# A change to a kernel

A Trainium2 kernel in Tile for eight cores. Each change is traced through the code before it is run; then its result is given, and at the end why.

## The inputs

From the reference program:

~~~python
kernel_name = 'mk_seq_preln_d1_jaxref_r4_aba6a8'
~~~

The reference program's inputs, by name, type and shape, before any split over the cores:

~~~text
L0_attn_x: bfloat16 [8, 1024, 256]
L0_attn_gamma: bfloat16 [256]
L0_attn_Wq: bfloat16 [256, 1024]
L0_attn_Wkv: bfloat16 [256, 2048]
L0_attn_W_bilinear: bfloat16 [16, 64, 64]
L0_attn_Wo: bfloat16 [1024, 256]
L0_ffn_ln1_g: bfloat16 [256]
L0_ffn_ln1_b: bfloat16 [256]
L0_ffn_w1: bfloat16 [1024, 256]
L0_ffn_b1: bfloat16 [1024]
L0_ffn_ln2_g: bfloat16 [1024]
L0_ffn_ln2_b: bfloat16 [1024]
L0_ffn_w2: bfloat16 [256, 1024]
L0_ffn_b2: bfloat16 [256]
~~~

## The kernel

This version passes the check below.

~~~python
import numpy as np
import concourse.bass as bass
import concourse.tile as tile
from concourse import mybir
FP32 = mybir.dt.float32
FP16 = mybir.dt.float16
BF16 = mybir.dt.bfloat16
ACT = mybir.ActivationFunctionType
ALU = mybir.AluOpType
AX = mybir.AxisListType
N = 1024
DIM = 256
NT = 8
NP = 8
EPS = 1e-5
def input_shard_spec():
    return {"L0_attn_x": (("core_a", "core_b", "hbm"), None, None)}
def _tables():
    d = 64
    theta = (1.0 / np.float32(10000.0) ** (np.arange(0, d, 2, dtype=np.float32) / np.float32(d))).astype(np.float32)
    fr = np.arange(N, dtype=np.float32)[:, None] * theta[None, :]
    emb = np.concatenate([fr, fr], axis=-1).astype(np.float32)
    c, s = np.cos(emb).T, np.sin(emb).T
    idx = np.arange(64)
    sgn = np.where(idx % 2 == 0, -1.0, 1.0)[:, None]
    cos2 = np.concatenate([c, c], 0)
    sin_signed = np.concatenate([s * sgn] * 2, 0)
    sin_partner = np.concatenate([s[idx ^ 1] * -sgn] * 2, 0)
    perm = (np.arange(128)[None, :] * 8 + np.arange(8)[:, None]).reshape(-1)
    tab = np.stack([cos2, sin_signed, sin_partner], 1)[:, :, perm].astype(np.float16)
    return tab
def kernel(tc, ins, outs):
    nc = tc.nc
    I = {k[3:]: v[tuple(slice(None) for _ in v.shape)] for k, v in ins.items()}
    out = outs[0]
    tab_np = _tables()
    tab_d = nc.inline_tensor(tab_np, name="rope_tab")
    eye_d = nc.inline_tensor(np.eye(128, dtype=np.float16), name="eye16")
    from contextlib import ExitStack
    with ExitStack() as st:
        cp = st.enter_context(tc.sbuf_pool(name="const", bufs=1))
        wp = st.enter_context(tc.sbuf_pool(name="work", bufs=2))
        dp = st.enter_context(tc.tile_pool(name="dram", bufs=1, space=bass.MemoryType.DRAM))
        psS = st.enter_context(tc.psum_pool(name="psS", bufs=3))
        psM = st.enter_context(tc.psum_pool(name="psM", bufs=2))
        evacs = []
        def late(f, *a, **k):
            evacs.append(lambda: f(*a, **k))
        evacs_v = []
        def late_v(f, *a, **k):
            evacs_v.append(lambda: f(*a, **k))
        def flush_v():
            for f in evacs_v:
                f()
            evacs_v.clear()
        def flush(both=True):
            if both:
                flush_v()
            for f in evacs:
                f()
            evacs.clear()
        qlive = set()
        qforce = [False]
        held = [0]
        used = [0]
        def mtile(shape, dt=FP32):
            return psM.tile(shape, dt, name="m", tag="m")
        ET = mybir.EngineType
        st.enter_context(tc.manual_schedule(engines={ET.PE, ET.DVE, ET.Activation, ET.Pool, ET.SP}))
        x_sb = cp.tile([128, NT, DIM], BF16, name="x_sb")
        xv = I["attn_x"][0].rearrange("(p t) d -> p t d", p=128)
        wq = cp.tile([128, 2, 1024], BF16, name="wq")
        wkv = cp.tile([128, 2, 2048], BF16, name="wkv")
        wkv_v = I["attn_Wkv"].rearrange("(c p) n -> p c n", p=128)
        ident = cp.tile([128, 128], FP16, name="ident")
        identb = cp.tile([128, 128], BF16, name="identb")
        vecs = cp.tile([128, 6, 2], BF16, name="vecs")
        tab = cp.tile([128, 3, 1024], FP16, name="tab")
        bd = cp.tile([128, NP, 128], BF16, name="bd")
        bdp = cp.tile([128, NP, 128], BF16, name="bdp")
        wo = cp.tile([128, 8, DIM], BF16, name="wo")
        b1f = cp.tile([128, 8], FP32, name="b1f")
        hv = cp.tile([128, 3, 8], BF16, name="hv")
        b2bc = cp.tile([128, DIM], BF16, name="b2bc")
        wt = wp.tile([128, 2, 8, DIM], BF16, name="g", tag="g", bufs=1)
        wz = wp.tile([128, 2, 8, DIM], BF16, name="gq", tag="gq", bufs=1)
        w1t = wt[:, 0].rearrange("p a b -> p (a b)")
        w2t = wt[:, 1].rearrange("p a b -> p (a b)")
        neg = wz[:, 0].rearrange("p a b -> p (a b)")
        nc.sync.dma_start(out=x_sb[:, 0:4], in_=xv[:, 0:4])
        nc.scalar.dma_start(out=x_sb[:, 4:8], in_=xv[:, 4:8])
        nc.gpsimd.dma_start(out=ident[:], in_=eye_d[:, :])
        nc.vector.memset(bd[:], 0.0)
        nc.vector.memset(bdp[:], 0.0)
        nc.gpsimd.dma_start(out=vecs[:, 0, :], in_=I["attn_gamma"].rearrange("(c p) -> p c", p=128), allow_slow_non_contiguous=True)
        nc.sync.dma_start(out=wkv[:, :, 0:1024], in_=wkv_v[:, :, 0:1024])
        nc.scalar.dma_start(out=wq[:], in_=I["attn_Wq"].rearrange("(c p) n -> p c n", p=128))
        nc.sync.dma_start(out=tab[:], in_=tab_d[:, :, :])
        W = I["attn_W_bilinear"]
        for par in range(2):
            o = 64 * par
            wv_ = W[par::2].rearrange("q d e -> d q e")
            (nc.sync if par else nc.scalar).dma_start(out=bd[o:o + 64, :, o:o + 64], in_=wv_)
            (nc.sync if par else nc.scalar).dma_start(out=bdp[o:o + 64:2, :, o:o + 64], in_=wv_[1::2])
            (nc.sync if par else nc.scalar).dma_start(out=bdp[o + 1:o + 64:2, :, o:o + 64], in_=wv_[0::2])
        def late_loads():
            nc.sync.dma_start_transpose(out=w1t.rearrange("p (a b) -> p a b", a=2), in_=I["ffn_w1"])
            nc.sync.dma_start_transpose(out=wt[:, 1], in_=I["ffn_w2"])
        def late_loads2():
            nc.gpsimd.dma_start(out=wkv[:, :, 1024:2048], in_=wkv_v[:, :, 1024:2048])
            nc.gpsimd.dma_start(out=hv[:, 1, :], in_=I["ffn_ln2_g"].rearrange("(c p) -> p c", p=128), allow_slow_non_contiguous=True)
            nc.gpsimd.dma_start(out=hv[:, 2, :], in_=I["ffn_ln2_b"].rearrange("(c p) -> p c", p=128), allow_slow_non_contiguous=True)
            nc.gpsimd.dma_start(out=vecs[:, 1, :], in_=I["ffn_ln1_g"].rearrange("(c p) -> p c", p=128), allow_slow_non_contiguous=True)
            nc.gpsimd.dma_start(out=vecs[:, 2, :], in_=I["ffn_ln1_b"].rearrange("(c p) -> p c", p=128), allow_slow_non_contiguous=True)
            nc.gpsimd.dma_start(out=hv[:, 0, :], in_=I["ffn_b1"].rearrange("(c p) -> p c", p=128), allow_slow_non_contiguous=True)
            nc.gpsimd.dma_start(out=b2bc[:], in_=I["ffn_b2"].partition_broadcast(128))
            nc.gpsimd.dma_start(out=wo[:], in_=I["attn_Wo"].rearrange("(c p) n -> p c n", p=128))
        st6 = cp.tile([128, NT, 6], FP32, name="st6")
        mv = cp.tile([128, NT, 2], FP32, name="mv")
        rr = cp.tile([128, NT], FP32, name="rr")
        xnT = cp.tile([128, 2, N], FP16, name="xnT")
        xh = cp.tile([128, NT, DIM], FP16, name="xh")
        gam = cp.tile([128, 2], FP32, name="gam")
        nc.gpsimd.tensor_copy(out=identb[:], in_=ident[:])
        mhalf = cp.tile([128, NT], FP32, name="mhalf")
        nc.gpsimd.memset(mhalf[:], -0.5)
        nc.gpsimd.tensor_copy(out=gam[:], in_=vecs[:, 0, :])
        def double_rstd(r, var, n):
            nc.gpsimd.tensor_scalar(out=r, in0=var, scalar1=1.0 + EPS, scalar2=EPS * EPS, op0=ALU.mult, op1=ALU.add)
            nc.gpsimd.tensor_tensor(out=r, in0=r, in1=mhalf[:, 0:n], op=ALU.pow)
        for h in range(2):
            for t in range(4 * h, 4 * h + 4):
                nc.vector.bn_stats(out=st6[:, t, :], in_=x_sb[:, t, :])
                nc.vector.bn_aggr(out=mv[:, t, :], in_=st6[:, t, :])
            double_rstd(rr[:, 4 * h:4 * h + 4], mv[:, 4 * h:4 * h + 4, 1], 4)
        for h in range(2):
            for t in range(4 * h, 4 * h + 4):
                nc.vector.tensor_scalar(out=xh[:, t, :], in0=x_sb[:, t, :], scalar1=mv[:, t, 0:1],
                                        scalar2=rr[:, t:t + 1], op0=ALU.subtract, op1=ALU.mult)
            for c in range(2):
                pt = mtile([128, 512], FP16)
                for i in range(4):
                    t = 4 * h + i
                    nc.tensor.transpose(out=pt[:, i * 128:(i + 1) * 128], in_=xh[:, t, c * 128:(c + 1) * 128], identity=ident[:])
                if c == 0:
                    nc.vector.tensor_scalar(out=xnT[:, c, h * 512:(h + 1) * 512], in0=pt[:], scalar1=gam[:, c:c + 1], scalar2=None, op0=ALU.mult)
                else:
                    nc.scalar.activation(out=xnT[:, c, h * 512:(h + 1) * 512], in_=pt[:], func=ACT.Copy, scale=gam[:, c:c + 1])
        kt = cp.tile([128, NP, N], FP16, name="kt")
        va = cp.tile([128, NT, 16, 65], FP16, name="va")
        qzt = cp.tile([128, NP, 2, 512], FP16, name="qz")
        qz = [qzt[:, p] for p in range(NP)]
        nc.gpsimd.memset(qzt[64:128, :, 0, :], 0.0)
        nc.gpsimd.memset(qzt[0:64, :, 1, :], 0.0)
        nc.gpsimd.memset(va[:, :, :, 64:65], 1.0)
        def g_k(p):
            kraw = wp.tile([128, N], FP16, name="kraw")
            for j in range(2):
                while held[0] or used[0]:
                    yield
                ps = mtile([128, 512])
                used[0] = 1
                for c in range(2):
                    nc.tensor.matmul(ps[:], wkv[:, c, p * 128:(p + 1) * 128], xnT[:, c, j * 512:(j + 1) * 512], start=c == 0, stop=c == 1)
                late(nc.scalar.copy, out=kraw[:, j * 512:(j + 1) * 512], in_=ps[:])
                yield
            kc = wp.tile([128, N], FP16, name="kc")
            ks = wp.tile([128, N], FP16, name="ks")
            for j in range(2):
                s = slice(j * 512, (j + 1) * 512)
                e = nc.vector if p == 0 else nc.gpsimd
                e.tensor_tensor(out=kc[:, s], in0=kraw[:, s], in1=tab[:, 0, s], op=ALU.mult)
                e.tensor_tensor(out=ks[:, s], in0=kraw[:, s], in1=tab[:, 2, s], op=ALU.mult)
            for _ in range(5):
                yield
            for j in range(2):
                while held[0] or used[0]:
                    yield
                ps = mtile([128, 512])
                used[0] = 1
                nc.tensor.matmul(ps[:], bd[:, p, :], kc[:, j * 512:(j + 1) * 512], start=True, stop=False)
                nc.tensor.matmul(ps[:], bdp[:, p, :], ks[:, j * 512:(j + 1) * 512], start=False, stop=True)
                if p > 0:
                    late(nc.scalar.mul, out=kt[:, p, j * 512:(j + 1) * 512], in_=ps[:], mul=0.125)
                else:
                    late_v(nc.vector.tensor_scalar, out=kt[:, p, j * 512:(j + 1) * 512], in0=ps[:], scalar1=0.125, scalar2=None, op0=ALU.mult)
                yield
        def g_v(p):
            for tb in range(2):
                while held[0] or used[0]:
                    yield
                ps = mtile([128, 4, 128])
                used[0] = 1
                for i in range(4):
                    t = tb * 4 + i
                    for c in range(2):
                        nc.tensor.matmul(ps[:, i, :], xnT[:, c, t * 128:(t + 1) * 128],
                                         wkv[:, c, 1024 + p * 128:1024 + (p + 1) * 128], start=c == 0, stop=c == 1)
                late(nc.scalar.copy, out=va[:, tb * 4:(tb + 1) * 4, 2 * p:2 * p + 2, 0:64],
                                         in_=ps[:].rearrange("p i (h d) -> p i h d", h=2))
                yield
        def g_q(p, half):
            o = half * 512
            while held[0] or used[0] or (len(qlive) >= 3 and not qforce[0]):
                yield
            qlive.add((p, half))
            ps = mtile([128, 512])
            used[0] = 1
            for c in range(2):
                nc.tensor.matmul(ps[:], wq[:, c, p * 128:(p + 1) * 128], xnT[:, c, o:o + 512], start=c == 0, stop=c == 1)
            qraw = wp.tile([128, 512], FP16, name="qraw", bufs=3)
            late(nc.scalar.copy, out=qraw[:], in_=ps[:])
            yield
            qsw = wp.tile([128, 512], FP16, name="qsw", bufs=3)
            nc.sync.dma_start(out=qsw[0:128:2, :], in_=qraw[1:128:2, :])
            nc.sync.dma_start(out=qsw[1:128:2, :], in_=qraw[0:128:2, :])
            qa = wp.tile([128, 512], FP16, name="qa", bufs=3)
            eq = nc.vector if (p, half) == (0, 0) else nc.gpsimd
            eq.tensor_tensor(out=qa[:], in0=qraw[:], in1=tab[:, 0, o:o + 512], op=ALU.mult)
            yield
            yield
            yield
            yield
            yield
            qb = wp.tile([128, 512], FP16, name="qb")
            eq.tensor_tensor(out=qb[:], in0=qsw[:], in1=tab[:, 1, o:o + 512], op=ALU.mult)
            if half:
                for par in range(2):
                    s = slice(64 * par, 64 * par + 64)
                    nc.gpsimd.tensor_tensor(out=qz[p][s, par, :], in0=qa[s, :], in1=qb[s, :], op=ALU.add)
            else:
                yield
                yield
                for par in range(2):
                    s = slice(64 * par, 64 * par + 64)
                    nc.vector.tensor_tensor(out=qz[p][s, par, :], in0=qa[s, :], in1=qb[s, :], op=ALU.add)
            qlive.discard((p, half))
            yield
        w1q = cp.tile([128, 2, 1024], BF16, name="w1q")
        gp = cp.tile([128, 8, 256], FP16, name="gp")
        g1s = cp.tile([128, 2, 2], FP32, name="g1s")
        dbc = cp.tile([128, DIM], FP32, name="dbc")
        sc = cp.tile([128, 8], FP32, name="sc")
        ones_bf = cp.tile([128, 1], BF16, name="ones_bf")
        ones16c = cp.tile([128, 1], FP16, name="ones16c")
        onesf = wp.tile([128, 256], FP32, name="onesf", tag="x1")
        ones16 = cp.tile([128, 128], FP16, name="ones16")
        ab = cp.tile([128, 2], FP32, name="ab")
        mn = cp.tile([128, 2], FP32, name="mn")
        g2f = cp.tile([128, 8, 1], FP32, name="g2f")
        def g_prep():
            nc.gpsimd.memset(ones_bf[:], 1.0 / 1024)
            nc.gpsimd.memset(ones16c[:], 1.0 / 1024)
            nc.gpsimd.memset(onesf[:], 1.0)
            nc.gpsimd.memset(ones16[:], 1.0 / 1024)
            nc.gpsimd.tensor_copy(out=b1f[:], in_=hv[:, 0, :])
            nc.gpsimd.tensor_copy(out=g2f[:, :, 0], in_=hv[:, 1, :])
            bb = wp.tile([128, 8, 128], BF16, name="bb", tag="aT")
            nc.gpsimd.tensor_copy(out=bb[:], in_=hv[:, 2, :].unsqueeze(2).to_broadcast([128, 8, 128]))
            while held[0] or used[0]:
                yield
            pm = mtile([128, 2])
            used[0] = 1
            held[0] = 1
            nc.tensor.matmul(pm[:], onesf[:, 0:128], ab[:], start=True, stop=True)
            yield
            nc.vector.tensor_scalar(out=mn[:], in0=pm[:], scalar1=1.0 / (1024 * 256), scalar2=EPS, op0=ALU.mult, op1=ALU.max)
            held[0] = 0
            nc.vector.reciprocal(out=sc[:, 0:2], in_=mn[:])
            nc.vector.reciprocal(out=sc[:, 2:4], in_=sc[:, 0:2])
            yield
            nc.gpsimd.tensor_scalar(out=sc[:, 4:5], in0=sc[:, 1:2], scalar1=sc[:, 1:2], scalar2=-1.0, op0=ALU.mult, op1=ALU.mult)
            nc.gpsimd.tensor_scalar(out=sc[:, 5:6], in0=sc[:, 4:5], scalar1=-EPS, scalar2=None, op0=ALU.mult)
            nc.gpsimd.tensor_scalar(out=g1s[:, 0, :], in0=vecs[:, 1, :], scalar1=sc[:, 2:3], scalar2=None, op0=ALU.mult)
            nc.gpsimd.tensor_scalar(out=g1s[:, 1, :], in0=vecs[:, 2, :], scalar1=sc[:, 2:3], scalar2=None, op0=ALU.mult)
            for src, dst, k in ((w2t, wz[:, 1].rearrange("p a b -> p (a b)"), 1),
                                (w1t, w1q[:].rearrange("p a b -> p (a b)"), 0)):
                nc.vector.tensor_scalar(out=neg, in0=src, scalar1=sc[:, k:k + 1], scalar2=-0.5, op0=ALU.mult, op1=ALU.is_lt)
                yield
                yield
                nc.vector.tensor_scalar(out=dst, in0=src, scalar1=sc[:, k:k + 1], scalar2=0.5, op0=ALU.mult, op1=ALU.is_gt)
                yield
                yield
                nc.vector.tensor_tensor(out=dst, in0=dst, in1=neg, op=ALU.subtract)
                yield
                yield
            w2q = wz[:, 1]
            g2 = xh
            for c in range(8):
                nc.gpsimd.tensor_scalar(out=g2[:, c, :], in0=w2q[:, c, :], scalar1=g2f[:, c, :], scalar2=None, op0=ALU.mult)
                yield
            yield
            while held[0] or used[0]:
                yield
            pc = mtile([128, DIM])
            used[0] = 1
            held[0] = 1
            for c in range(8):
                nc.tensor.matmul(pc[:], ones16[:], g2[:, c, :], start=c == 0, stop=c == 7)
            yield
            csum = wp.tile([128, DIM], FP16, name="csum", tag="qraw", bufs=3)
            nc.vector.tensor_copy(out=csum[:], in_=pc[:])
            held[0] = 0
            yield
            for c in range(8):
                nc.vector.tensor_tensor(out=gp[:, c, 0:DIM], in0=g2[:, c, :], in1=csum[:], op=ALU.subtract)
                if c % 2 == 1:
                    yield
            while held[0] or used[0]:
                yield
            pd = mtile([128, DIM])
            used[0] = 1
            held[0] = 1
            for c in range(8):
                nc.tensor.matmul(pd[:], bb[:, c, :], w2q[:, c, :], start=c == 0, stop=c == 7)
            yield
            nc.vector.scalar_tensor_tensor(out=dbc[:], in0=pd[:], scalar=sc[:, 3:4], in1=b2bc[:], op0=ALU.mult, op1=ALU.add)
            held[0] = 0
            yield
        SENDS = ((0, 2), (2, 4), (4, 5), (5, 6), (6, 7), (7, 8))
        every = [dp.tile([8, 128, t1 - t0, DIM], BF16, name=f"every{t0}") for t0, t1 in SENDS]
        obuf = cp.tile([128, NT, DIM], BF16, name="obuf")
        x1d = {}
        posted = set()
        out_ready = set()
        normed = set()
        def g_post(t, attn, hslot, hTt):
            aT = wp.tile([128, 8, 128], FP16, name="aT", tag="aT")
            nc.sync.dma_start_transpose(out=aT[:], in_=attn)
            for _ in range(8 if t in (4, 5) else 4):
                yield
            while held[0] or used[0]:
                yield
            py = mtile([128, DIM])
            held[0] = 1
            used[0] = 1
            for c in range(8):
                nc.tensor.matmul(py[:], aT[:, c, :], wo[:, c, :], start=c == 0, stop=False)
            nc.tensor.matmul(py[:], identb[:], x_sb[:, t, :], start=False, stop=True)
            yield
            x1 = wp.tile([128, DIM], FP32, name="x1")
            late(nc.scalar.copy, out=x1[:], in_=py[:])
            held[0] = 0
            yield
            yield
            s6 = wp.tile([128, 6], FP32, name="s6")
            m2 = wp.tile([128, 2], FP32, name="m2")
            r2 = wp.tile([128, 2], FP32, name="r2")
            nc.vector.bn_stats(out=s6[:], in_=x1[:])
            nc.vector.bn_aggr(out=m2[:], in_=s6[:])
            double_rstd(r2[:, 0:1], m2[:, 1:2], 1)
            nc.gpsimd.tensor_scalar(out=r2[:, 1:2], in0=m2[:, 0:1], scalar1=r2[:, 0:1], scalar2=-1.0, op0=ALU.mult, op1=ALU.mult)
            yield
            xd = wp.tile([128, DIM], FP32, name="xd", bufs=4)
            nc.gpsimd.tensor_tensor(out=xd[:], in0=x1[:], in1=dbc[:], op=ALU.add)
            x1d[t] = xd
            yield
            xh1 = wp.tile([128, DIM], FP16, name="xh1")
            late(nc.scalar.activation, out=xh1[:], in_=x1[:], func=ACT.Identity, scale=r2[:, 0:1], bias=r2[:, 1:2])
            yield
            while held[0] or used[0]:
                yield
            pt = mtile([128, 2, 128], FP16)
            used[0] = 1
            for c in range(2):
                nc.tensor.transpose(out=pt[:, c, :], in_=xh1[:, c * 128:(c + 1) * 128], identity=ident[:])
            for c in range(2):
                o = hTt[:, c, hslot * 128:(hslot + 1) * 128]
                late(nc.scalar.activation, out=o, in_=pt[:, c, :], func=ACT.Identity,
                     scale=g1s[:, 0, c:c + 1], bias=g1s[:, 1, c:c + 1])
            yield
            posted.add(t)
        def up1(o, hTs, hc):
            for c in range(2):
                nc.tensor.matmul(o, w1q[:, c, hc * 128:(hc + 1) * 128], hTs[:, c], start=c == 0, stop=c == 1)
        bursts = []
        def g_ffn(tiles, hTt):
            n = 128 * len(tiles)
            while not posted.issuperset(tiles):
                yield
            g = wp.tile([128, 8, 512], FP16, name="g", tag="g", bufs=1)
            gq = wp.tile([128, 8, 512], BF16, name="gq", tag="gq", bufs=1)
            def burst():
                for h in range(0, 8, 2):
                    S = psS.tile([128, N], FP32, name="S", tag="S")
                    for i in range(2):
                        up1(S[:, i * 512:i * 512 + n], hTt[:, :, 0:n], h + i)
                    for i in range(2):
                        hc = h + i
                        nc.scalar.activation(out=g[:, hc, 0:n], in_=S[:, i * 512:i * 512 + n], func=ACT.Gelu, bias=b1f[:, hc:hc + 1])
                        nc.gpsimd.tensor_tensor(out=gq[:, hc, 0:n], in0=g[:, hc, 0:n], in1=g[:, hc, 0:n], op=ALU.mult)
            bursts.append(burst)
            for _ in range(3 + len(tiles)):
                yield
            for i, t in enumerate(tiles):
                if i == 2:
                    for _ in range(8):
                        yield
                s = slice(i * 128, (i + 1) * 128)
                while held[0] or used[0]:
                    yield
                pq = mtile([128, 2])
                held[0] = 1
                used[0] = 1
                for hc in range(8):
                    nc.tensor.matmul(pq[:, 0:1], g[:, hc, s], ones16c[:], start=hc == 0, stop=hc == 7)
                for hc in range(8):
                    nc.tensor.matmul(pq[:, 1:2], gq[:, hc, s], ones_bf[:], start=hc == 0, stop=hc == 7)
                yield
                q = wp.tile([128, 4], FP32, name="q4", bufs=3)
                nc.scalar.copy(out=q[:, 0:2], in_=pq[:])
                held[0] = 0
                nc.gpsimd.tensor_tensor(out=q[:, 2:3], in0=q[:, 0:1], in1=q[:, 0:1], op=ALU.mult)
                nc.gpsimd.tensor_tensor(out=q[:, 2:3], in0=q[:, 2:3], in1=q[:, 1:2], op=ALU.subtract)
                nc.gpsimd.tensor_scalar(out=q[:, 1:2], in0=q[:, 2:3], scalar1=sc[:, 4:5], scalar2=sc[:, 5:6], op0=ALU.mult, op1=ALU.add)
                nc.gpsimd.tensor_tensor(out=q[:, 3:4], in0=q[:, 1:2], in1=mhalf[:, 0:1], op=ALU.pow)
                while held[0] or used[0]:
                    yield
                po = mtile([128, 256])
                held[0] = 1
                used[0] = 1
                for hc in range(8):
                    nc.tensor.matmul(po[:], g[:, hc, s], gp[:, hc, :], start=hc == 0, stop=hc == 7)
                yield
                nc.vector.scalar_tensor_tensor(out=obuf[:, t, :], in0=po[:], scalar=q[:, 3:4], in1=x1d[t][:], op0=ALU.mult, op1=ALU.add)
                held[0] = 0
                out_ready.add(t)
                yield
        attA = cp.tile([128, 4, 1024], FP16, name="attA")
        attB = cp.tile([128, 2, 1024], FP16, name="attB")
        attn = {4: attB[:, 0], 5: attB[:, 1]}
        for t in range(4):
            attn[t] = attA[:, t]
        attn[6], attn[7] = attA[:, 0], attA[:, 1]
        hA = cp.tile([128, 2, 512], FP16, name="hA")
        hB = cp.tile([128, 2, 512], FP16, name="hB")
        units = [(p, t) for p in range(NP) for t in range(4)] + [(p, t) for p in range(NP) for t in (4, 5)] + [(p, t) for t in (6, 7) for p in range(NP)]
        LAG = 4
        starts = {}
        deadline = {}
        def at(slot, gen, due=None):
            starts.setdefault(slot, []).append(gen)
            deadline[gen] = slot if due is None else due
        gk = {p: g_k(p) for p in range(NP)}
        gq_ = {(p, h): g_q(p, h) for p in range(NP) for h in range(2)}
        gv = {p: g_v(p) for p in range(NP)}
        for p in range(NP):
            b = 8 * p
            at(max(b - 18, 0), gk[p], b - 4)
            at(max(b - 20, 0), gq_[p, 0], b - 6)
            at(max(b - 6, 0), gv[p], b + 6)
            at(40 + 5 * p, gq_[p, 1], 50 + 4 * p)
        at(24, g_prep(), 0)
        for i in range(4):
            at(2 * LAG + 65 + 2 * i, g_post(i, attn[i], i, hA))
        at(80, g_ffn([0, 1, 2, 3], hA))
        for i in range(4, 6):
            at(105 + 3 * (i - 4), g_post(i, attn[i], i - 4, hB))
        post6 = g_post(6, attn[6], 2, hB)
        at(119, post6)
        Pt, PTs, Ss, Os = {}, {}, {}, {}
        def finish(g):
            if g in active:
                active.remove(g)
            used[0] = 0
            flush()
            qforce[0] = True
            for i in range(300):
                assert i < 200
                if next(g, 0) == 0:
                    break
                flush()
                used[0] = 0
                if i > 20:
                    for o in list(active):
                        if next(o, 0) == 0:
                            active.remove(o)
                        flush()
                        used[0] = 0
            qforce[0] = False
            flush()
        def qk(s):
            if s > 127 or s in qkd:
                return
            qkd.add(s)
            p, t = units[s // 2]
            if s % 2 == 0:
                finish(gk[p])
                finish(gq_[p, t // 4])
            par, tl = s % 2, t % 4
            S = psS.tile([128, N], FP32, name="S", tag="S")
            Ss[s] = S
            for j in range(2):
                nc.tensor.matmul(S[:, j * 512:(j + 1) * 512], qz[p][:, par, tl * 128:(tl + 1) * 128],
                                 kt[:, p, j * 512:(j + 1) * 512], start=True, stop=True)
        qkd = set()
        nms = {}
        def soft_max(s):
            nm = nms[s] = wp.tile([128, 1], FP32, name="nm", bufs=6)
            nc.vector.tensor_reduce(out=nm[:], in_=Ss[s][:], axis=AX.X, op=ALU.max, negate=True)
        def soft_exp(s):
            u, par = s // 2, s % 2
            if par == 0:
                Pt[u] = wp.tile([128, 2, N], FP16, name="P", tag="P", bufs=5)
            P, S = Pt[u], Ss.pop(s)
            nc.scalar.activation(out=P[:, par, :], in_=S[:], func=ACT.Exp, bias=nms.pop(s)[:, 0:1])
            if u == 63:
                return
            if par == 1:
                PTs[u] = wp.tile([128, 16, 128], FP16, name="PT", tag="PT", bufs=5)
                nc.sync.dma_start_transpose(out=PTs[u][:], in_=P[:].rearrange("p a n -> p (a n)"))
        def pv(s):
            u, par = s // 2, s % 2
            p, t = units[u]
            if u // 2 not in Os:
                Os[u // 2] = mtile([128, 2, 2, 65])
            PT, O = PTs[u], Os[u // 2]
            for c in range(8):
                nc.tensor.matmul(O[:, u % 2, par, :], PT[:, par * 8 + c, :], va[:, c, 2 * p + par, :], start=c == 0, stop=c == 7)
            if par == 1:
                PTs.pop(u)
        rcs = {}
        def norm_r(w):
            rcs[w] = wp.tile([128, 2, 2, 1], FP32, name="rc", bufs=3)
            nc.vector.reciprocal(out=rcs[w][:], in_=Os[w][:, :, :, 64:65])
        def norm_m(w):
            O = Os.pop(w)
            rc = rcs.pop(w)
            (p, t), (p2, t2) = units[2 * w], units[2 * w + 1]
            if t == t2:
                nc.vector.tensor_tensor(out=attn[t][:, p * 128:(p + 2) * 128].rearrange("p (a h d) -> p a h d", a=2, h=2),
                                        in0=O[:, :, :, 0:64], in1=rc[:].to_broadcast([128, 2, 2, 64]), op=ALU.mult)
            else:
                att, i = (attA, t) if t < 4 else (attB, t - 4)
                nc.vector.tensor_tensor(out=att[:, i:i + 2, p * 128:(p + 1) * 128].rearrange("p a (h d) -> p a h d", h=2),
                                        in0=O[:, :, :, 0:64], in1=rc[:].to_broadcast([128, 2, 2, 64]), op=ALU.mult)
            for v in (2 * w, 2 * w + 1):
                normed.add(units[v])
        active = []
        junk = wz[:, 1].rearrange("p a b -> p (a b)")
        def g_abs(k):
            nc.scalar.activation(out=junk, in_=wt[:, k].rearrange("p a b -> p (a b)"), func=ACT.Abs, accum_out=ab[:, k:k + 1])
            yield
        k0, q0 = gk[0], gq_[0, 0]
        def step(g):
            used[0] = 0
            next(g)
            flush()
        late_loads()
        step(q0)
        step(k0)
        step(k0)
        step(k0)
        step(q0)
        step(gq_[1, 0])
        step(gk[1])
        step(gk[1])
        late_loads2()
        step(g_abs(0))
        step(g_abs(1))
        step(k0)
        step(k0)
        step(k0)
        step(k0)
        for _ in range(5):
            step(q0)
        finish(q0)
        finish(k0)
        qk(0)
        qk(1)
        step(gk[1])
        step(gq_[1, 0])
        active.extend((gq_[1, 0], gk[1]))
        nextpv = [0]
        dues = []
        def slot(s):
            used[0] = 0
            soft_max(s)
            for w in dues:
                norm_r(w)
                norm_m(w)
            dues.clear()
            flush_v()
            burst = bursts.pop(0) if bursts else None
            if burst:
                soft_exp(s)
                burst()
            if nextpv[0] % 4 == 0:
                qk(s + 2)
            k = 0
            while nextpv[0] <= s - 2 * LAG or (k == 1 and s >= 114 and nextpv[0] <= s - 5 and nextpv[0] % 4):
                pv(nextpv[0])
                if nextpv[0] % 4 == 3:
                    dues.append(nextpv[0] // 4)
                nextpv[0] += 1
                k += 1
                if nextpv[0] % 4 == 0:
                    qk(s + 2)
            qk(s + 2)
            active.extend(g for g in starts.pop(s, []) if g not in active)
            for g in sorted(active, key=lambda g: deadline.get(g, 0)):
                try:
                    next(g)
                except StopIteration:
                    active.remove(g)
            if not burst:
                soft_exp(s)
            flush(False)
        ov = out.rearrange("b (p t) d -> b p t d", p=128)
        is0 = nc.sync.partition_id() == 0
        groups = [list(range(8))]
        def send(cc, sem, k):
            t0, t1 = SENDS[k]
            e = every[k]
            inc = cc.remote_dma_broadcast_einops(e[:].rearrange("r p t d -> r p (t d)"), obuf[:, t0:t1, :].rearrange("p t d -> p (t d)"),
                                                 remote_sem=sem, repeat="R p f -> S R p f")
            cc.wait_inc(sem, inc, acquire=[e[:]])
        is0g = nc.gpsimd.partition_id() == 0
        def store(k, r=slice(0, 8), eng=None):
            t0, t1 = SENDS[k]
            if eng is not None:
                eng.dma_start(out=ov[r, :, t0:t1, :], in_=every[k][r], cond=is0g)
                return
            nc.sync.dma_start(out=ov[r, :, t0:t1, :], in_=every[k][r], cond=is0)
        sent = 0
        hold = 0
        for s in range(128):
            if s >= hold and sent < 1 and out_ready.issuperset(range(2 * sent, 2 * sent + 2)):
                with tc.collective(replica_groups=groups, shared_outs=[every[sent][:]], sems=1) as cc:
                    send(cc, cc.sems[0], sent)
                sent += 1
                hold = s + 11
            slot(s)
        flush()
        assert not starts and sent == 1
        for g in list(active):
            if g is not post6:
                finish(g)
        def post_ln(t, py):
            x1 = wp.tile([128, DIM], FP32, name="x1")
            nc.vector.tensor_tensor(out=x1[:], in0=py, in1=x_sb[:, t, :], op=ALU.add)
            s6 = wp.tile([128, 6], FP32, name="s6")
            m2 = wp.tile([128, 2], FP32, name="m2")
            r2 = wp.tile([128, 1], FP32, name="r2")
            nc.vector.bn_stats(out=s6[:], in_=x1[:])
            nc.vector.bn_aggr(out=m2[:], in_=s6[:])
            double_rstd(r2[:], m2[:, 1:2], 1)
            return x1, m2, r2
        def post_xh(t, x1, m2, r2):
            xh1 = wp.tile([128, DIM], FP16, name="xh1")
            nc.vector.tensor_scalar(out=xh1[:], in0=x1[:], scalar1=m2[:, 0:1], scalar2=r2[:], op0=ALU.subtract, op1=ALU.mult)
            pt = mtile([128, 2, 128], FP16)
            for c in range(2):
                nc.tensor.transpose(out=pt[:, c, :], in_=xh1[:, c * 128:(c + 1) * 128], identity=ident[:])
            o = hB[:, :, (t - 4) * 128:(t - 3) * 128]
            nc.vector.tensor_scalar(out=o[:, 0], in0=pt[:, 0, :], scalar1=g1s[:, 0, 0:1], scalar2=g1s[:, 1, 0:1], op0=ALU.mult, op1=ALU.add)
            nc.scalar.activation(out=o[:, 1], in_=pt[:, 1, :], func=ACT.Identity, scale=g1s[:, 0, 1:2], bias=g1s[:, 1, 1:2])
        def post_xd(t, x1):
            xd = wp.tile([128, DIM], FP32, name="xd", bufs=4)
            nc.vector.tensor_tensor(out=xd[:], in0=x1[:], in1=dbc[:], op=ALU.add)
            x1d[t] = xd
        gt = wp.tile([128, 8, 512], FP16, name="g", tag="g", bufs=1)
        gqt = wp.tile([128, 8, 512], BF16, name="gq", tag="gq", bufs=1)
        def cols(t):
            return slice((t - 4) * 128, (t - 3) * 128)
        def ffn_up(t0, t1, part=None):
            n = (t1 - t0) * 128
            a = (t0 - 4) * 128
            k = 512 // n
            for h in range(0, 8, 2 * k) if part is None else (2 * k * part,):
                S = psS.tile([128, N], FP32, name="S", tag="S")
                for i in range(2 * k):
                    up1(S[:, i * n:(i + 1) * n], hB[:, :, a:a + n], h + i)
                for i in range(2 * k):
                    nc.scalar.activation(out=gt[:, h + i, a:a + n], in_=S[:, i * n:(i + 1) * n], func=ACT.Gelu, bias=b1f[:, h + i:h + i + 1])
        def ffn_sq(t0, t1, eng):
            a, b = (t0 - 4) * 128, (t1 - 4) * 128
            for h in range(2):
                v = slice(4 * h, 4 * h + 4)
                eng.tensor_tensor(out=gqt[:, v, a:b], in0=gt[:, v, a:b], in1=gt[:, v, a:b], op=ALU.mult)
        def ffn_down(t):
            W = psS.tile([128, N], FP32, name="S", tag="S")
            for hc in range(8):
                nc.tensor.matmul(W[:, 512:512 + DIM], gt[:, hc, cols(t)], gp[:, hc, :], start=hc == 0, stop=hc == 7)
            for hc in range(8):
                nc.tensor.matmul(W[:, 0:1], gt[:, hc, cols(t)], ones16c[:], start=hc == 0, stop=hc == 7)
            for hc in range(8):
                nc.tensor.matmul(W[:, 1:2], gqt[:, hc, cols(t)], ones_bf[:], start=hc == 0, stop=hc == 7)
            return W
        def ffn_scale(W):
            q = wp.tile([128, 4], FP32, name="q4", bufs=3)
            nc.vector.tensor_copy(out=q[:, 0:2], in_=W[:, 0:2])
            nc.vector.scalar_tensor_tensor(out=q[:, 2:3], in0=q[:, 0:1], scalar=q[:, 0:1], in1=q[:, 1:2], op0=ALU.mult, op1=ALU.subtract)
            nc.vector.tensor_scalar(out=q[:, 1:2], in0=q[:, 2:3], scalar1=sc[:, 4:5], scalar2=sc[:, 5:6], op0=ALU.mult, op1=ALU.add)
            nc.gpsimd.tensor_tensor(out=q[:, 3:4], in0=q[:, 1:2], in1=mhalf[:, 0:1], op=ALU.pow)
            return q
        def ffn_out(t, W, q):
            nc.vector.scalar_tensor_tensor(out=obuf[:, t, :], in0=W[:, 512:512 + DIM], scalar=q[:, 3:4], in1=x1d[t][:], op0=ALU.mult, op1=ALU.add)
        def norm(w):
            norm_r(w)
            norm_m(w)
        PTs[63] = wp.tile([128, 16, 128], FP16, name="PT", tag="PT", bufs=5)
        def pe_transpose(par):
            T = psS.tile([128, N], FP32, name="S", tag="S")[:, 0:512].bitcast(FP16).rearrange("p (c n) -> p c n", c=8)
            for c in range(8):
                nc.tensor.transpose(out=T[:, c, :], in_=Pt[63][:, par, c * 128:(c + 1) * 128], identity=ident[:])
            nc.vector.tensor_copy(out=PTs[63][:, 8 * par:8 * par + 8, :], in_=T)
        nc.scalar.activation(out=sc[:, 6:7], in_=sc[:, 0:1], func=ACT.Gelu)
        cc_ctx = tc.collective(replica_groups=groups, shared_outs=[e[:] for e in every[1:]], sems=5)
        with cc_ctx as cc:
            store(0)
            send(cc, cc.sems[4], 1)
            store(1)
            for w in dues:
                norm(w)
            for v in range(nextpv[0], 122):
                pv(v)
                if v % 4 == 3:
                    norm(v // 4)
            pe_transpose(0)
            ffn_up(4, 6, 0)
            pe_transpose(1)
            for v in range(max(nextpv[0], 122), 124):
                pv(v)
            norm(30)
            pv(126)
            pv(127)
            aT7 = wp.tile([128, 8, 128], FP16, name="aT", tag="aT")
            ffn_up(4, 6, 1)
            py7t = psS.tile([128, N], FP32, name="S", tag="S")
            py7 = py7t[:, 0:DIM]
            pt7 = py7t[:, 512:1024].bitcast(FP16).rearrange("p (c n) -> p c n", c=8)
            pv(124)
            pv(125)
            norm(31)
            for c in range(6):
                nc.tensor.transpose(out=pt7[:, c, :], in_=attn[7][:, c * 128:(c + 1) * 128], identity=ident[:])
            nc.vector.tensor_copy(out=aT7[:, 0:6, :], in_=pt7[:, 0:6, :])
            finish(post6)
            pt8 = mtile([128, 2, 128], FP16)
            for c in range(2):
                nc.tensor.transpose(out=pt8[:, c, :], in_=attn[7][:, 768 + c * 128:896 + c * 128], identity=ident[:])
            nc.vector.tensor_copy(out=aT7[:, 6:8, :], in_=pt8[:])
            for c in range(8):
                nc.tensor.matmul(py7, aT7[:, c, :], wo[:, c, :], start=c == 0, stop=c == 7)
            ffn_sq(4, 6, nc.vector)
            ln7 = post_ln(7, py7)
            W4 = ffn_down(4)
            ffn_up(6, 7)
            q4 = ffn_scale(W4)
            post_xh(7, *ln7)
            ffn_out(4, W4, q4)
            send(cc, cc.sems[0], 2)
            store(2)
            W5 = ffn_down(5)
            q5 = ffn_scale(W5)
            ffn_up(7, 8)
            ffn_sq(6, 7, nc.vector)
            ffn_out(5, W5, q5)
            send(cc, cc.sems[1], 3)
            store(3)
            W6 = ffn_down(6)
            post_xd(7, ln7[0])
            q6 = ffn_scale(W6)
            ffn_sq(7, 8, nc.vector)
            W7 = ffn_down(7)
            ffn_out(6, W6, q6)
            send(cc, cc.sems[2], 4)
            q7 = ffn_scale(W7)
            ffn_out(7, W7, q7)
            send(cc, cc.sems[3], 5)
            store(4)
            store(5)
~~~

## The check

Each version is built for the chip and then run in the instruction-level simulator with its race detector on. The run must end, and the outputs must be finite and agree with the reference within bounds. A version can fail by a data race, a semaphore race, a deadlock, NaN or inf, wrong values, a read of memory that it has not written, or a refusal by the build. The simulator fills memory that was never written with NaN and refuses most reads of bytes that still belong to an earlier tile. Tile gives a tile its slot at its first write; tiles of one tag take their slots in the order in which the code first writes them, while other ready work may be reordered; a deadlock over slots is found when the kernel is built. The race detector takes semaphore waits and drains, with what follows from them, as order. Queue order serves between TensorE's matmuls and transposes, except in the row-tile case below; on another engine it does not order a compute instruction's write after an earlier compute instruction's read, whatever the distance. It also counts as data races, when nothing orders them, two engines on one PSUM bank and 32-partition quadrant, reads included; two matmuls from different row tiles of one tiling mode into one bank and quadrant; and two Pool instructions in which different Q7 cores both read or both write the same 16 partitions, the cores being counted from each operand's start partition. A wait on an engine's compute instruction covers its earlier compute instructions. Most reads of SBUF or PSUM bytes last written under another tensor's name are refused, padding included.

## Change 1, to the kernel above

~~~diff
--- before.py
+++ after.py
@@ -588,7 +588,7 @@
             if nextpv[0] % 4 == 0:
                 qk(s + 2)
             k = 0
-            while nextpv[0] <= s - 2 * LAG or (k == 1 and s >= 114 and nextpv[0] <= s - 5 and nextpv[0] % 4):
+            while nextpv[0] <= s - (10 if 92 <= s < 118 else 2 * LAG) or (k == 1 and s >= 114 and nextpv[0] <= s - 5 and nextpv[0] % 4):
                 pv(nextpv[0])
                 if nextpv[0] % 4 == 3:
                     dues.append(nextpv[0] // 4)
~~~

### Trace

1. The diff has one hunk, inside `slot(s)`. The bound of the `pv` loop becomes `nextpv[0] <= s - 10` for slots 92 to 117 and stays `s - 8` elsewhere (`LAG = 4`). It moves `pv` calls, and with them `dues`, the `norm_r`/`norm_m` writes of `attn`, the lifetime of the `PT` tag (bufs=5), the `m` PSUM tiles in `Os`, and the place of `qk(s + 2)`. No shape or operand changes.

2. First trips. Slot 91 runs `pv(83)` and leaves `nextpv` at 84. Slot 92 tests 84 <= 82 and slot 93 tests 84 <= 83, so neither runs a `pv`. Slot 94 tests 84 <= 84 and runs `pv(84)`. From there slot s runs `pv(s - 10)` up to slot 113, which runs `pv(103)`.

3. Late trips.
 - Slot 114 runs `pv(104)`. The second clause (k == 1, 105 <= 109, 105 % 4 = 1) then runs `pv(105)`.
 - Slot 115 tests 106 <= 105 and runs none.
 - Slot 116 runs 106 and 107; slot 117 runs none.
 - Slot 118 is back to `s - 8` = 110 and runs 108, 109 and 110.
 - Slot 119 runs 111, and slot 120 meets 112. That is where the old code also stands at slot 120, so the tail after the loop sees the old counts.

4. Are five `PT` slots enough? `PTs[u]` is first written in slot 2u+1 by `dma_start_transpose`. Unit u-5 has its last reader, `pv(2u-9)`, in that same slot, since s - 10 = 2u - 9. Units u-4 to u are live, which is five tiles for `bufs=5`. In an ordinary slot, `soft_exp(s)` comes after the loop, so the release is already written.

5. A burst slot calls `soft_exp(s)` before the `pv` loop. Could that lock up? The transpose on SP would wait for a `pv` written later on PE. The burst matmuls ahead of that `pv` need S tiles freed by the Exp and Gelu activations, and those do not wait for this transpose. The `pv` itself reads a PT from an older transpose. No cycle appears in the printed lines.

6. Do the consumers of `attn` still follow its writers? Their start slots are constants: `at(105 + 3 * (i - 4), g_post(i, attn[i], i - 4, hB))` puts tile 4 at 105 and tile 5 at 108, and `at(119, post6)` handles tile 6. The first thing `g_post` does on its first `next` is `nc.sync.dma_start_transpose(out=aT[:], in_=attn)`, with no test of `normed`.

7. Tile 4 takes units 32 to 47, pairs `(p, 4), (p, 5)`. The last pair is w = 23 (p = 7), complete after `pv(95)`. In the old code `pv(95)` falls in slot 103 and `norm_m(23)` at the head of slot 104, before slot 105. Now `pv(95)` falls in slot 105 and appends 23 to `dues`. The loop `for w in dues:` has already run in that slot, so `norm_m(23)` is issued in slot 106.

8. In slot 105, after the `pv` loop, `active.extend(...)` adds `g_post(4)`, and `next(g)` issues the transpose of `attn[4] = attB[:, 0]`, all 1024 columns. Columns 896 to 1023 are written only by `norm_m(23)` through `att[:, i:i + 2, p * 128:(p + 1) * 128]` with p = 7.

9. Does anything fill those columns earlier? `attB` is a `cp` tile with `bufs=1`. It has no memset, and the other writers into it cover p = 0 to 6. In program order the transpose comes first, so Tile records the later `norm_m(23)` as a write after a read and makes it wait for the transpose. Tile's dependencies keep the wrong order on every schedule. The transpose reads 128 columns that were never written, which the simulator holds as NaN. They would then pass through `aT` into the `py` matmul with `wo`.

10. Remaining places. Tile 5 starts at slot 108, after slot 106, so it is safe. Tile 6 needs w = 27: `pv(111)` is now in slot 119 and its norm in slot 120, while `post6` transposes in slot 119. Columns 768 to 1023 of `attA[:, 0]` would still hold tile 0's attention, a finite stale read later than the first fault. `g_post` for tiles 0 to 3 starts at 73 to 79, before the window.

11. Weighing: the PT count is tight but closes in step 4. The read of unwritten `attB` columns in slot 105 is certain on every schedule and comes ahead of tile 6's stale values. Because ordering is kept, no race is expected. The forecast is a read of never-written memory, with NaN as the nearest alternative description.

Verdict before the run: it reads memory that it has not written, or goes out of bounds (chance of passing: 3 in 100).

### Result

The version read memory that it had not written, or went out of bounds.

~~~text
concourse.bass_interp.WorkerFailure: Worker process crashed during simulation: 1 (exit code 1), 2 (exit code 1), 3 (exit code 1), 4 (exit code 1), 5 (exit code 1), 6 (exit code 1), 7 (exit code 1)
Worker 1 raised RuntimeError: Attempt to read data for sbuf tensor attB_228 (id: 45) accessed memory that's partially uninitialized
(The other workers' errors are in this exception's `raised`, and on stderr.)
~~~

## Trying a fix

Steps 7 to 9 found the fault: attB in worker 1's message is what tile 4's transpose reads in slot 105, before norm_m(23) in slot 106. Step 10's start at 119 slips likewise before norm_m(27). The consumers' starts must follow, keeping the new lag.

~~~diff
--- before.py
+++ after.py
@@ -456,7 +456,7 @@
         at(80, g_ffn([0, 1, 2, 3], hA))
         for i in range(4, 6):
-            at(105 + 3 * (i - 4), g_post(i, attn[i], i - 4, hB))
+            at(106 + 3 * (i - 4), g_post(i, attn[i], i - 4, hB))
         post6 = g_post(6, attn[6], 2, hB)
-        at(119, post6)
+        at(120, post6)
         Pt, PTs, Ss, Os = {}, {}, {}, {}
         def finish(g):
~~~

norm_m(23) and norm_m(27) stand at the heads of slots 106 and 120, ahead of the generators in those slots, so both transposes read complete rows. Tile 5 moves to 109, keeping the spacing of three. The risks are post6 having one step fewer before the tail, which finish(post6) makes up, and shifted turns for the two m slots and held. The five PT slots already passed the build. These risks look small. Chance of passing: 88 in 100.

The patched version passed the check.

The run confirms that the build and the simulator accept both later starts; the patched version was not run on a chip. The patch cures the fault and keeps the whole lag change. It gives up one slot of earlier start for tiles 4, 5 and 6. Tile 5 did not need it, since slot 108 already followed `norm_m(23)`. The hunk for `post6` was not tested alone. Another mend would be to hold each `g_post` until `normed` contains every unit of its tile; that was not run.

## Why change 1 failed

The deciding rule is that Tile takes dependencies from program order, so a reader written ahead of its writer gets no wait on that writer. In the passing kernel `pv(95)` ran in slot 103 and its norm in 104, one slot ahead of the constant start of the reader. Nothing but that distance protected it, as `g_post` does not test `normed`. A chip would be harmed too (not run): the transpose would take leftover SBUF bytes for those columns, and rows of tile 4 would come out wrong.

The trace in hindsight. The forecast was right, and by the right cause. Steps 7 to 9 decided it, and they hold.

The result does not show step 10's second fault, because the run stopped earlier; that fault was not run by itself. By the code it is real in the failing version: the norm is in slot 120 and the reader in 119. In the patched version `post6` starts in slot 120, where the `dues` loop issues `norm_m(27)` before the generators are stepped.

Step 5's burst-slot doubt is settled as the step has it: the message comes from the simulation, so the build, which finds a deadlock over slots, had passed. The patched version keeps the lag of 10 in slots 92 to 117 and passes as well.

To carry over. When a change delays a producer in a hand-scheduled slot loop, recompute the slot of the last write for each consumer started at a constant slot, including any one-slot deferral such as `dues`, because Tile keeps the program order, even where that order puts the reader ahead of the write it needs.
